# A change to a kernel

A Trainium2 kernel in raw Bass. Each change is traced through the code before it is run; then its result is given, and at the end why.

## The inputs

From the reference program:

~~~python
kernel_name = 'mk_gnn_resnorm_d4_gnn_r8_716dd4'
~~~

The reference program's inputs, by name, type and shape:

~~~text
x: float32 [6250, 64]
src: int32 [200000]
dst: int32 [200000]
edge_attr_128: float32 [200000, 128]
edge_attr_16: float32 [200000, 16]
edge_attr_64: float32 [200000, 64]
L0_gnn_W: float32 [64, 64]
L0_gnn_b: float32 [64]
L1_gnn_W1: float32 [64, 64]
L1_gnn_b1: float32 [64]
L1_gnn_W2: float32 [64, 64]
L1_gnn_b2: float32 [64]
L2_gnn_fc_w: float32 [128, 256]
L2_gnn_fc_b: float32 [128]
L2_gnn_bn1_w: float32 [128]
L2_gnn_bn1_b: float32 [128]
L2_gnn_bn2_w: float32 [64]
L2_gnn_bn2_b: float32 [64]
L3_gnn_We: float32 [2, 16, 64]
L3_gnn_be: float32 [2, 64]
L3_gnn_Wpre: float32 [2, 128, 64]
L3_gnn_bpre: float32 [2, 64]
L3_gnn_Wpost: float32 [2, 448, 64]
L3_gnn_bpost: float32 [2, 64]
L3_gnn_Wlin: float32 [2, 64, 64]
L3_gnn_blin: float32 [2, 64]
L3_gnn_gamma: float32 [2, 64]
L3_gnn_beta: float32 [2, 64]
~~~

## The kernel

This version passes the check below. Parts that the changes do not touch are left out, as marked.

~~~python
import concourse.bass as bass
from concourse import mybir
from contextlib import ExitStack
N, E, F = 6250, 200000, 64
P = 128
NT = -(-N // P)
NP = NT * P
LAST = N - (NT - 1) * P
J = 4
BLK = P * J
U = 4
NB = -(-(-(-(E // 2) // BLK)) // U) * U
H = NB * BLK
IT = NB // U
BASE1 = E - H
OVER = H - BASE1
BIG = 3e38
SOFT, GCN1, GCN2, STAT, MSG, PNA1, PNA2 = range(7)
GATHER = (SOFT, GCN1, GCN2, STAT, PNA1, PNA2)
SCANS = (SOFT, GCN1, GCN2, MSG, PNA1, PNA2)
PNA = (PNA1, PNA2)
UNITS = {SOFT: 3, GCN1: 1, GCN2: 1, MSG: 1, PNA1: 3, PNA2: 3}
GS = 4
GROUPS = [(a, min(a + GS, NT)) for a in range(0, NT, GS)]
NG = len(GROUPS)
class Ring:
    def __init__(self, sem, name, adds):
        self.sems = [sem(f"{name}{u}") for u in range(U)]
        self.adds, self.base, total = adds, {}, 0
        for p in range(7):
            self.base[p] = total
            total += adds.get(p, 0) * IT
    def done(self, engine, p, i, u, back=0):
        own = u >= back
        value = i * self.adds[p] + (self.base[p] + self.adds[p] * own)
        if not (isinstance(value, int) and value <= 0):
            engine.wait_ge(self.sems[u - back if own else u - back + U], value)
    def all_done(self, engine, p):
        for u in range(U):
            engine.wait_ge(self.sems[u], self.base[p] + IT * self.adds[p])
def gnn_kernel(nc, x, src, dst, ea128, ea16, ea64, W0, b0, W1, b1, W2, b2, fcw, fcb, bn1w, bn1b,
               bn2w, bn2b, We, be, Wpre, bpre, Wpost, bpost, Wlin, blin, gamma, beta, out):
    f32, bf16, i32, u16 = mybir.dt.float32, mybir.dt.bfloat16, mybir.dt.int32, mybir.dt.uint16
    ALU, ACT, AX = mybir.AluOpType, mybir.ActivationFunctionType, mybir.AxisListType
    dram = lambda name, shape, dt=f32: nc.dram_tensor(name, shape, dt, kind="Internal").ap()
    keep_d = dram("keep_d", (2, H), bf16)
    table_d = [dram(f"table_d{p}", (NP, F)) for p in range(4)]
    tsrc_d, tdst_d = dram("tsrc_d", (NP, 2 * F)), dram("tdst_d", (NP, 2 * F))
    runs1_d, runs3_d = dram("runs1_d", (2 * H, F)), dram("runs3_d", (2 * H, 3 * F))
    seed_d = dram("seed_d", (2 * H, 2 * F))
    total_d = dram("total_d", (NB, P, 2, BLK))
    ctx = ExitStack()
    with ctx:
        sb = lambda name, shape, dt=f32: ctx.enter_context(nc.sbuf_tensor(name, shape, dt))
        pb = lambda name, shape, dt=f32: ctx.enter_context(nc.psum_tensor(name, shape, dt))
        sem = lambda name: ctx.enter_context(nc.semaphore(name))
        ident, onesN = sb("ident", [P, P]), sb("onesN", [P, P])
        tri, ones = sb("tri", [P, P]), sb("ones", [P, P])
        valid = sb("valid", [P, 1])
        src_all = sb("src_all", [P, 2, NB, J], u16)
        dlo, dhi = sb("dlo", [P, 2, NB, J], bf16), sb("dhi", [P, 2, NB, J], bf16)
        iota = sb("iota", [P, P], bf16)
        idx_src = sb("idx_src", [P, U, 2 * J], i32)
        mid_i, mid_row = sb("mid_i", [2, 1], i32), sb("mid_row", [2, 2 * F])
        arena = sb("arena", [P, 2 * U * 2 * BLK])
        gat = arena[:, 0:U * 2 * BLK].rearrange("p (u j h c) -> p u j h c", u=U, j=J, h=2)
        seed = arena[:, U * 2 * BLK:2 * U * 2 * BLK].rearrange("p (u h j c) -> p u h j c", u=U, j=J, h=2)
        zbuf = arena[:, 0:U * 2 * BLK].rearrange("p (u n) -> p u n", u=U)
        ebuf = arena[:, U * 2 * BLK:2 * U * 2 * BLK].rearrange("p (u n) -> p u n", u=U)
        gat1 = arena[:, :].rearrange("p (u m) -> p u m", u=U)[:, :, 0:2 * J * F]
        attr = sb("attr", [P, 2, 2 * J * P])
        keep = sb("keep", [P, 2, 2 * BLK], bf16)
        neg, pos = sb("neg", [P, 2, 2 * BLK], bf16), sb("pos", [P, 2, 2 * BLK], bf16)
        res = sb("res", [P, 2, 3, BLK + 1])
        dif, expd = sb("dif", [P, 2, 2 * BLK]), sb("expd", [P, 2, 2 * BLK])
        eT = dif
        msg = dif[:, :, :].rearrange("p a (b n) -> p (a b) n", n=BLK)
        mex = sb("mex", [P, BLK])
        hot_lo = pos[:, :, :].rearrange("p s (n c) -> p s n c", c=P)
        hot_hi = sb("hot_hi", [P, 2, 2 * J, NT], bf16)
        obuf = sb("obuf", [P, 2, 2 * J * 3 * F])
        obuf_f = obuf[:, :, :].rearrange("p s n -> p (s n)")
        feat = sb("feat", [P, NT, 4 * F])
        xres, tab = sb("xres", [P, NT, F]), sb("tab", [P, NT, F])
        tmp, tmp2 = (arena[:, n * NT * F:(n + 1) * NT * F].rearrange("p (w c) -> p w c", c=F) for n in range(2))
        row0 = sb("row0", [P, 3 * F])
        cnt, pre, endf, flag, full, dinv, amp, mu, var = (
            sb(n, [P, NT]) for n in ("cnt", "pre", "endf", "flag", "full", "dinv", "amp", "mu", "var"))
        endi, starti = sb("endi", [P, NT], i32), sb("starti", [P, NT], i32)
        deglo, deghi = sb("deglo", [P, NT]), sb("deghi", [P, NT])
        aT = expd
        stats = feat[:, :, :].rearrange("p w c -> p (w c)")[:, 0:2 * NB * 6].rearrange("p (n k) -> p n k", k=6)
        agg2 = sb("agg2", [P, 2])
        bnsc, bnbi = sb("bnsc", [P, 2]), sb("bnbi", [P, 2])
        nrow = sb("nrow", [P, 4, F])
        col1 = sb("col1", [P, 4])
        w0T = sb("w0T", [F, F])
        w1s, w2s = sb("w1s", [F, F]), sb("w2s", [F, F])
        wdT, wsT, weT = sb("wdT", [F, P]), sb("wsT", [F, P]), sb("weT", [P, P])
        wtop, wbot = sb("wtop", [F, 2, F]), sb("wbot", [F, 2, F])
        weS, weST = sb("weS", [16, 2, F]), sb("weST", [F, 2, 16])
        cS = sb("cS", [16, 2, F])
        wblk = sb("wblk", [P, 2, J, P])
        wpost = obuf_f[:, 0:512].rearrange("p (l n c) -> p l n c", l=2, n=4)
        wpostT = obuf_f[0:F, 512:1536].rearrange("p (l n c) -> p l n c", l=2, n=4)
        wlin = sb("wlin", [F, 2, F])
        wcomb = sb("wcomb", [P, 2, 2, 2 * F])
        vecs = sb("vecs", [F, 2, 2])
        vecb = obuf_f[0:F, 1536:2048].rearrange("p (l n c) -> p l n c", l=2, n=2)
        fcraw, wraw0 = obuf_f[:, 2048:2304], obuf_f[0:F, 2304:2304 + F]
        B = {n: sb("B" + n, [P, k * F]) for n, k in (
            ("b0", 1), ("b1", 1), ("b2", 1), ("fcb", 2), ("bn2w", 1), ("bn2b", 1), ("bpre", 2),
            ("blin", 2), ("gamma", 2), ("beta", 2))}
        bnw_c, bnb_c = sb("bnw_c", [P, 2]), sb("bnb_c", [P, 2])
        pm = pb("pm", [P, 2, BLK])
        pt = pb("pt", [P, 3, BLK])
        pe_ = pb("pe_", [P, 2, BLK])
        ph = pb("ph", [P, BLK])
        one = lambda ps, k=1: {p: k for p in ps}
        ring = lambda name, adds: Ring(sem, name, adds)
        s_idx = ring("s_idx", one(GATHER))
        s_gat = ring("s_gat", one(GATHER, 2 * J * 16))
        s_att = ring("s_att", {SOFT: 32, STAT: 32, MSG: 64, PNA1: 32, PNA2: 32})
        s_kee = ring("s_kee", one((*SCANS, STAT), 32))
        s_neg = ring("s_neg", one((SOFT, *PNA)))
        s_eT = ring("s_eT", one((STAT, *PNA)))
        s_eC = ring("s_eC", one((STAT, *PNA)))
        s_col = ring("s_col", one(GATHER))
        s_zero_out = ring("s_zero_out", one((GCN1, GCN2), 16))
        s_sed = ring("s_sed", one((STAT,), 32))
        s_seT = ring("s_seT", one((STAT,)))
        s_cus = ring("s_cus", one(GATHER))
        s_hot = ring("s_hot", one((SOFT,)))
        s_hus = ring("s_hus", one((SOFT,)))
        s_dif = ring("s_dif", one((SOFT,)))
        s_exp = ring("s_exp", one((SOFT,)))
        s_abs = ring("s_abs", one((MSG,)))
        s_e1 = ring("s_e1", one((MSG,)))
        s_ln = ring("s_ln", one((MSG,)))
        s_sp = ring("s_sp", one((MSG,)))
        s_sg = ring("s_sg", one((MSG,)))
        s_res = ring("s_res", one((*SCANS, STAT)))
        s_row = ring("s_row", one(SCANS))
        s_rev = ring("s_rev", one(SCANS))
        s_out = ring("s_out", one((*SCANS, STAT), 16))
        s_lk = ring("s_lk", {SOFT: 3, MSG: 3, **one((GCN1, GCN2, STAT, *PNA), 0)})
        s_c, s_ld, s_w, s_wp, s_wc, s_wd = (sem(n) for n in ("s_c", "s_ld", "s_w", "s_wp", "s_wc", "s_wd"))
        s_kw, s_kd, s_dve, s_pre, s_zero = (sem(n) for n in ("s_kw", "s_kd", "s_dve", "s_pre", "s_zero"))
        s_h, s_cum, s_cnt, s_end, s_endg, s_r0, s_free = (sem(n) for n in (
            "s_h", "s_cum", "s_cnt", "s_end", "s_endg", "s_r0", "s_free"))
# ... lines 151 to 158 left out
        def feats(w, c):
            return feat[:, w, c * P:(c + 1) * P]
        ENDS = (SOFT, GCN1, GCN2, MSG, PNA1, PNA2)
        CALLS = [
# ... lines 163 to 168 left out
            (feats, P, 2, lambda c: wcomb[:, 0, c, :], 2 * F),
            (lambda w, c: feat[:, w, 0:F], F, 1, lambda c: wtop[:, 1, :], F),
            (feats, P, 2, lambda c: wcomb[:, 1, c, :], 2 * F),
        ]
        STEPS = [(k, g, c) for k, call in enumerate(CALLS) for g in range(NG) for c in range(call[2])]
        first_step = {k: next(n for n, s in enumerate(STEPS) if s[0] == k) for k in range(len(CALLS))}
        calls_before = {SOFT: 0, GCN1: 2, GCN2: 3, STAT: 5, MSG: 5, PNA1: 6, PNA2: 8}
        LOADED = 16 * (4 + 2 * 10 + 6 + 4 + 8 + 2)
        TABLE = {GCN1: 16, GCN2: 32, STAT: 64, PNA1: 80, PNA2: 96}
        SKIP = OVER % BLK
        assert OVER // BLK == 1
        wide = feat[:, :, :].rearrange("p w c -> p (w c)").bitcast(i32)
        EW = 2 * H // P
        cur_i, prev_i, src_i, dst_i, lo_i, hi_i = (wide[:, n * EW:(n + 1) * EW] for n in range(6))
        as_blocks = lambda a: a.rearrange("p (h b j) -> p h b j", h=2, j=J)
        flat = lambda a: a[:, :, :, :].rearrange("p h b j -> p (h b j)")
        keep_w = hot_lo[:, :, :, :].rearrange("p s n c -> p (s n c)")[:, 0:EW]
        blk = lambda i, u: i * U + u
        @block.sync
        def _(sp):
            nload = 0
            def load(o, i):
                nonlocal nload
                sp.dma_start(o, i).then_inc(s_ld, 16)
                nload += 1
            for h, e0 in ((0, 0), (1, BASE1)):
                for to, of in ((dst_i, dst), (src_i, src)):
                    sp.dma_start(as_blocks(to)[:, h, :, :], of[e0:e0 + H].rearrange("(b p j) -> p b j", p=P, j=J))\
                      .then_inc(s_pre, 16)
            half = H // P
# ... lines 199 to 216 left out
                load(vecs[:, l, 0:1], be[l, :].rearrange("(c a) -> c a", a=1))
                load(vecs[:, l, 1:2], bpost[l, :].rearrange("(c a) -> c a", a=1))
            for n, v in (("b0", b0), ("b1", b1), ("b2", b2), ("fcb", fcb), ("bn2w", bn2w), ("bn2b", bn2b)):
                load(B[n][:, :], v.rearrange("(a c) -> a c", a=1).broadcast_to([P, v.shape[0]]))
            for n, v in (("bpre", bpre), ("blin", blin), ("gamma", gamma), ("beta", beta)):
                load(B[n][:, :], v.rearrange("(a l) c -> a (l c)", a=1).broadcast_to([P, 2 * F]))
            for part in range(2):
                for h in range(2):
                    at = slice(h * F, h * F + F)
                    load(bnw_c[at, part:part + 1], bn1w[part * F:part * F + F].rearrange("(c a) -> c a", a=1))
                    load(bnb_c[at, part:part + 1], bn1b[part * F:part * F + F].rearrange("(c a) -> c a", a=1))
            sp.wait_ge(s_zero, 1)
            load(xres[:, 0:NT - 1, :], x[0:(NT - 1) * P, :].rearrange("(w p) c -> p w c", p=P))
            load(xres[0:LAST, NT - 1, :], x[(NT - 1) * P:N, :])
            assert nload * 16 == LOADED
            sp.wait_ge(s_wc, 1)
            for l in range(2):
                for j in range(J):
                    for h in range(2):
                        r = h * F + j * 16
                        sp.dma_start(wblk[r:r + 16, l, j, h * F:h * F + F], cS[:, l, :]).then_inc(s_wd, 16)
            sp.dma_start(mid_i[:, :], dst[H:H + 1].rearrange("(a n) -> a n", a=1).broadcast_to([2, 1])).then_inc(s_mi, 16)
            sp.wait_ge(s_kw, 1)
            for h in range(2):
                sp.dma_start(keep_d[h, :].rearrange("(p n) -> p n", p=P), keep_w[:, h * half:(h + 1) * half]).then_inc(s_kd, 16)
            sp.wait_ge(s_kd, 32)
            def attr_load(p, i, u):
                if p not in (SOFT, STAT, MSG, *PNA):
                    return
                (s_abs if p == MSG else s_col).done(sp, p, i, u, back=2)
                b = blk(i, u)
                for h, e0 in ((0, 0), (1, BASE1)):
                    rows = bass.ds(b * BLK + e0, BLK)
                    if p == SOFT:
                        to = attr[:, u % 2, 0:2 * J * F].rearrange("p (j h c) -> p j h c", j=J, h=2)[:, :, h, :]
                        of = ea64[rows, :].rearrange("(p j) c -> p j c", j=J)
                    elif p == STAT:
                        to = attr[:, u % 2, h * J * P:(h + 1) * J * P]
                        of = ea128[rows, :].rearrange("(p j) c -> p (j c)", j=J)
                    elif p in PNA:
                        to = attr[:, u % 2, h * F:h * F + F]
                        of = ea16[rows, :].rearrange("(p j) c -> p (j c)", j=J)
                    if p == MSG:
                        for part in range(2):
                            sp.dma_start(attr[h * F:h * F + F, u % 2, part * BLK:(part + 1) * BLK],
                                         total_d[bass.ds(b, 1), part * F:part * F + F, h, :]
                                         .rearrange("a c n -> (a c) n")).then_inc(s_att.sems[u], 16)
                    else:
                        sp.dma_start(to, of).then_inc(s_att.sems[u], 16)
            def seed_work(p, i, u):
                b = blk(i, u)
                if p in (GCN1, GCN2):
                    r0 = (0, H)[p == GCN2]
                    sp.dma_start(seed_d[bass.ds(b * BLK + r0, BLK), :].rearrange("(p j) c -> p (j c)", j=J),
                                 attr[:, 0, 0:J * 2 * F]).then_inc(s_zero_out.sems[u], 16)
                elif p == STAT:
                    s_seT.done(sp, p, i, u, back=U)
                    for h in range(2):
                        sp.dma_start(seed[:, u, h, :, :].rearrange("p j c -> p (j c)"),
                                     seed_d[bass.ds(b * BLK + h * H, BLK), :].rearrange("(p j) c -> p (j c)", j=J))\
                          .then_inc(s_sed.sems[u], 16)
            def mask_load(p, i, u):
                if u % 2:
                    return
                s_res.done(sp, p, i, u, back=U - 1)
                if p == STAT:
                    for h, to in enumerate((keep, neg)):
                        sp.dma_start(to[:, u // 2, :],
                                     keep_d[h:h + 1, bass.ds(blk(i, u) * BLK, 2 * BLK)].broadcast_to([P, 2 * BLK]))\
                          .then_inc(s_kee.sems[u], 16)
                    return
                for h in range(2):
                    sp.dma_start(keep[h * F:h * F + F, u // 2, :],
                                 keep_d[h:h + 1, bass.ds(blk(i, u) * BLK, 2 * BLK)].broadcast_to([F, 2 * BLK]))\
                      .then_inc(s_kee.sems[u], 16)
            ntab = 0
            for p in range(7):
                if p == GCN1:
                    sp.wait_ge(s_at0, 1)
                if p == STAT:
                    s_zero_out.all_done(sp, GCN2)
                    sp.wait_ge(s_td, 16 * 4)
                    sp.wait_ge(s_mid, 16)
                    sp.wait_ge(s_sc, 16 * NT)
                    sp.dma_start(seed_d[H + OVER:H + OVER + 1, :], mid_row[0:1, :]).then_inc(s_mi, 16)
                    sp.wait_ge(s_mi, 32)
                if p == MSG:
                    s_out.all_done(sp, STAT)
                for u in range(U):
                    mask_load(p, 0, u)
                    seed_work(p, 0, u)
                    attr_load(p, 0, u)
                with sp.Fori(1, IT) as i:
                    for u in range(U):
                        mask_load(p, i, u)
                        seed_work(p, i, u)
                        attr_load(p, i, u)
                if p == STAT:
                    s_out.all_done(sp, STAT)
                    sp.dma_start(eT[:, 0, 0:BLK - SKIP], total_d[OVER // BLK, :, 1, SKIP:BLK]).then_inc(s_t1, 16)
                    continue
                s_out.all_done(sp, p)
                r, k = (runs3_d, 3) if UNITS[p] == 3 else (runs1_d, 1)
                if p > 0:
                    sp.wait_ge(s_free, ENDS.index(p))
                sp.dma_start(row0[:, 0:k * F], r[H - 1:H, :].broadcast_to([P, k * F])).then_inc(s_r0, 16)
                if p == GCN2:
                    sp.wait_ge(s_tb, 3)
                    sp.dma_start(tsrc_d.rearrange("(w p) c -> p w c", p=P), feat[:, :, 0:2 * F]).then_inc(s_td, 16)
                    sp.wait_ge(s_tb, 4)
                    sp.dma_start(tdst_d.rearrange("(w p) c -> p w c", p=P), feat[:, :, 2 * F:4 * F]).then_inc(s_td, 16)
                elif p != PNA2:
                    n = {SOFT: 0, GCN1: 1, MSG: 2, PNA1: 3}[p]
                    sp.wait_ge(s_tb, {0: 1, 1: 2, 2: 5, 3: 6}[n])
                    sp.dma_start(table_d[n].rearrange("(w p) c -> p w c", p=P), tab[:, :, :]).then_inc(s_td, 16)
            sp.wait_ge(s_tb, 7)
# ... lines 333 to 336 left out
        def _(g):
# ... lines 338 to 351 left out
            def rows(p, i, u):
                s_idx.done(g, p, i, u)
                s_col.done(g, p, i, u, back=U)
                g.sem_inc(s_go, 1)
                table = {SOFT: x, GCN1: table_d[0], GCN2: table_d[1], STAT: tsrc_d,
                         PNA1: table_d[2], PNA2: table_d[3]}[p]
                for h in range(2):
                    for j in range(J):
                        to = gat[:, u, j, h, :] if p == STAT else gat1[:, u, (j * 2 + h) * F:(j * 2 + h + 1) * F]
                        idx = idx_src[:, u, h * J + j:h * J + j + 1]
                        g.indirect_dma_start(out=to, out_offset=None, in_=table,
                                             in_offset=bass.IndirectOffsetOnAxis(ap=idx, axis=0))\
                         .then_inc(s_gat.sems[u], 16)
            nend = 0
            for p in range(7):
                if p != MSG:
                    if p != SOFT:
                        g.wait_ge(s_td, TABLE[p])
                    if p == STAT:
                        g.wait_ge(s_mi, 16)
                        g.indirect_dma_start(out=mid_row[:, :], out_offset=None, in_=tdst_d,
                                             in_offset=bass.IndirectOffsetOnAxis(ap=mid_i[:, 0:1], axis=0)).then_inc(s_mid, 16)
                        for q in (GCN1, GCN2):
                            s_zero_out.all_done(g, q)
                        for w in range(NT):
                            g.indirect_dma_start(out=seed_d, out_offset=bass.IndirectOffsetOnAxis(ap=starti[:, w:w + 1], axis=0),
                                                 in_=feat[:, w, 2 * F:4 * F], in_offset=None,
                                                 bounds_check=2 * H - 1, oob_is_err=False).then_inc(s_sc, 16)
                    for u in range(U):
# ... lines 381 to 388 left out
                if p > 0:
                    g.wait_ge(s_free, ENDS.index(p))
                r, k = (runs3_d, 3) if UNITS[p] == 3 else (runs1_d, 1)
                for w in range(NT):
                    g.indirect_dma_start(out=feat[:, w, F:F + k * F], out_offset=None, in_=r,
                                         in_offset=bass.IndirectOffsetOnAxis(ap=endi[:, w:w + 1], axis=0))\
                     .then_inc(s_endg, 16)
        @block.tensor
        def _(pe):
# ... lines 398 to 400 left out
            def tp(o, i, k):
                return nc.tensor.transpose(o, i, ident[0:k, 0:k])
# ... lines 403 to 420 left out
            last.then_inc(s_w, 1)
            pe.wait_ge(s_wc, 1)
            pe.wait_ge(s_wd, 16 * 16)
            def turn_features(p, i, u):
                if p not in (STAT, *PNA):
                    return
                s_att.done(pe, p, i, u)
                s_eC.done(pe, p, i, u, back=1)
                if p == STAT:
                    for h in range(2):
                        for j in range(J):
                            last = nc.tensor.transpose(pe_[:, h, j:BLK:J], attr[:, u % 2, (h * J + j) * P:(h * J + j + 1) * P], ident[:, :])
                else:
                    last = nc.tensor.transpose(pe_[:, 0, 0:P], attr[:, u % 2, 0:P], ident[:, :])
                last.then_inc(s_eT.sems[u], 1)
            def columns(p, i, u):
# ... lines 437 to 439 left out
                s_gat.done(pe, p, i, u)
                s_cus.done(pe, p, i, u, back=2)
                if p == SOFT:
                    s_att.done(pe, p, i, u)
                if p in (STAT, *PNA):
                    s_eC.done(pe, p, i, u)
                if p == STAT:
                    for h in range(2):
                        to = (pm[:, h, :], pt[:, 1 + h, :])[s]
                        mm(to, weT[:, :], eT[:, s, h * BLK:(h + 1) * BLK], start=True, stop=False, skip_group_check=True)
                        for j in range(J):
                            last = mm(to[:, j:BLK:J], gat[:, u, j, h, :], ident[:, :],
                                      start=False, stop=True, skip_group_check=True)
                else:
                    for j in range(J):
                        to = pm[:, s, j:BLK:J]
                        if p == SOFT:
                            mm(to, attr[:, u % 2, j * P:(j + 1) * P], ident[:, :], start=True, stop=False, skip_group_check=True)
                        if p in PNA:
                            mm(to, wblk[:, PNA.index(p), j, :], eT[:, s, 0:P], start=True, stop=False, skip_group_check=True)
                        last = mm(to, gat1[:, u, j * P:(j + 1) * P], ident[:, :],
                                  start=(p in (GCN1, GCN2)), stop=True, skip_group_check=True)
                last.then_inc(s_col.sems[u], 1)
            def turn_seeds(p, i, u):
                if p != STAT:
                    return
                s_sed.done(pe, p, i, u)
                s_res.done(pe, p, i, u, back=1)
                for h in range(2):
                    for j in range(J):
                        last = nc.tensor.transpose((pt[:, 0, :], ph[:, :])[h][:, j:BLK:J], seed[:, u, h, j, :], ident[:, :])
                last.then_inc(s_seT.sems[u], 1)
            def turn_back(p, i, u):
# ... lines 473 to 480 left out
                s_res.done(pe, p, i, u)
                s_rev.done(pe, p, i, u, back=1)
                for k in range(UNITS[p]):
                    for j in range(J):
# ... lines 485 to 487 left out
            def small_product(n, o, w, v):
                pe.wait_ge(s_p2s, n)
                mm(o, w, v, start=True, stop=True).then_inc(s_p2d, 1)
            def node_matmuls(calls):
                steps = [n for n, s in enumerate(STEPS) if s[0] in calls]
                def turn(n):
                    k, gr, c = STEPS[n]
                    rows_, width = CALLS[k][0], CALLS[k][1]
                    if n == first_step[k]:
                        pe.wait_ge(s_in, k + 1)
                    if n >= 2:
                        pe.wait_ge(s_tc, n - 1)
                    a, z = GROUPS[gr]
                    for w in range(a, z):
                        last = nc.tensor.transpose(pe_[0:width, n % 2, (w - a) * P:(w - a + 1) * P], rows_(w, c), ident[:, :])
                    last.then_inc(s_tr, 1)
                def product(n):
                    k, gr, c = STEPS[n]
                    _, width, chunks, weight, cols = CALLS[k]
                    G = k * NG + gr
                    pe.wait_ge(s_tc, n + 1)
                    if c == 0 and G >= 2:
                        pe.wait_ge(s_po, G - 1)
                    a, z = GROUPS[gr]
                    for w in range(a, z):
                        last = mm(pm[:, G % 2, (w - a) * cols:(w - a + 1) * cols], aT[0:width, n % 2, (w - a) * P:(w - a + 1) * P],
                                  weight(c), start=(c == 0 and w == a), stop=(c == chunks - 1), skip_group_check=True)
                    last.then_inc(s_mm, 1)
                turn(steps[0])
                for n in steps:
                    if n + 1 <= steps[-1] and STEPS[n + 1][0] == STEPS[n][0]:
                        turn(n + 1)
                        product(n)
# ... lines 521 to 524 left out
            for p in range(7):
                if p == SOFT:
                    pe.wait_ge(s_wc, 2)
                    mm(ph[:, 0:NT], hot_lo[:, 1, 0, :], hot_hi[:, 1, 0, :], start=True, stop=False, skip_group_check=True).then_inc(s_h, 1)
                if p != SOFT:
# ... lines 530 to 534 left out
                def body(i, end):
                    for u in range(U):
                        nxt, nx2 = (i + (u + 1) // U, (u + 1) % U), (i + (u + 2) // U, (u + 2) % U)
                        if not (end and u + 1 >= U):
                            columns(p, *nxt)
                        if not (end and u + 2 >= U):
                            turn_features(p, *nx2)
                        if not (end and u + 1 >= U):
                            turn_seeds(p, *nxt)
                        turn_back(p, i, u)
# ... lines 545 to 577 left out
                elif p == PNA1:
# ... lines 579 to 581 left out
                    node_matmuls([7])
                elif p == PNA2:
                    node_matmuls([8])
                    small_product(7, ph[:, 0:F], onesN[:, :], nrow[:, 0, :])
                    small_product(8, ph[:, F:2 * F], onesN[:, :], nrow[:, 1, :])
        @block.scalar
        def _(act):
            A = nc.scalar.activation
            def masks(p, i, u):
                if p not in (SOFT, *PNA) or u % 2:
                    return
                v = u // 2
                s_kee.done(act, p, i, u)
                s_res.done(act, p, i, u, back=U - 1)
                if p in PNA:
                    A(pos[:, v, :], keep[:, v, :], ACT.Copy, scale=-BIG, bias=BIG)
                A(neg[:, v, :], keep[:, v, :], ACT.Copy, scale=BIG, bias=-BIG).then_inc(s_neg.sems[u], 1)
            def rows_out(p, i, u):
                s_row.done(act, p, i, u)
                s_out.done(act, p, i, u, back=2)
                K, s = UNITS[p], u % 2
                to = obuf[:, s, 0:2 * J * K * F]
                for k in range(K):
                    last = A(to.rearrange("p (h j k c) -> p k j h c", h=2, j=J, k=K)[:, k, :, :, :],
                             pt[:, k, :].rearrange("p (j h c) -> p j h c", j=J, h=2), ACT.Copy)
                last.then_inc(s_rev.sems[u], 1)
                s_rev.done(act, p, i, u)
                r = runs3_d if K == 3 else runs1_d
                act.dma_start(r.rearrange("(h n) c -> h n c", h=2)[:, bass.ds(blk(i, u) * BLK, BLK), :]
                              .rearrange("h (p j) c -> p h (j c)", j=J),
                              to.rearrange("p (h q) -> p h q", h=2)).then_inc(s_out.sems[u], 16)
            def features(p, i, u):
                s_eT.done(act, p, i, u)
                s_col.done(act, p, i, u, back=2)
                s = u % 2
                if p == STAT:
                    A(eT[:, s, :], pe_[:, :, :].rearrange("p h n -> p (h n)"), ACT.Copy).then_inc(s_eC.sems[u], 1)
                else:
                    A(eT[:, s, 0:P], pe_[:, 0, 0:P], ACT.Copy).then_inc(s_eC.sems[u], 1)
            def logs(i, u):
                s_abs.done(act, MSG, i, u)
                A(ebuf[:, u, :], ebuf[:, u, :], ACT.Exp, scale=-1.0).then_inc(s_e1.sems[u], 1)
                s_e1.done(act, MSG, i, u)
                A(ebuf[:, u, :], ebuf[:, u, :], ACT.Ln, bias=1.0).then_inc(s_ln.sems[u], 1)
            def gate(i, u):
                s_sp.done(act, MSG, i, u)
                A(zbuf[:, u, 0:BLK], zbuf[:, u, 0:BLK], ACT.Exp).then_inc(s_sg.sems[u], 1)
            def body(p, i, end):
                for u in range(U):
                    nxt, nx2 = (i + (u + 1) // U, (u + 1) % U), (i + (u + 2) // U, (u + 2) % U)
                    if p in (STAT, *PNA) and not (end and u + 2 >= U):
                        features(p, *nx2)
                    masks(p, i, u)
# ... lines 635 to 638 left out
                    if p == STAT:
                        s_cus.done(act, p, i, u)
                        act.dma_start(total_d[bass.ds(blk(i, u), 1), :, :, :].rearrange("a p h n -> (a p) (h n)"),
                                      expd[:, s, :]).then_inc(s_out.sems[u], 16)
                        continue
                    if p == MSG:
                        if not (end and u + 2 >= U):
                            logs(*nx2)
                        if not (end and u + 1 >= U):
                            gate(*nxt)
                        if u > 0:
                            rows_out(p, i, u - 1)
                        elif not (isinstance(i, int) and i == 0):
                            rows_out(p, i - 1, U - 1)
                        continue
                    rows_out(p, i, u)
            def node_copies(calls):
                for n, (k, gr, c) in enumerate(STEPS):
                    if k not in calls:
                        continue
                    act.wait_ge(s_tr, n + 1)
                    if n >= 2:
                        act.wait_ge(s_mm, n - 1)
                    width, cols = CALLS[k][1], (GROUPS[gr][1] - GROUPS[gr][0]) * P
                    A(aT[0:width, n % 2, 0:cols], pe_[0:width, n % 2, 0:cols], ACT.Copy).then_inc(s_tc, 1)
            asked = 0
            def small(o, i, f, **kw):
                nonlocal asked
                asked += 1
                act.wait_ge(s_a2s, asked)
                A(o, i, f, **kw).then_inc(s_a2d, 1)
            act.wait_ge(s_wc, 1)
            for p in range(7):
                if p in (STAT, *PNA):
                    features(p, 0, 0)
                    features(p, 0, 1)
                if p == MSG:
                    small(col1[:, 2:4], col1[:, 0:2], ACT.Sqrt)
                    act.wait_ge(s_wc, 3)
                    act.preload_act_table_set("natural_log_exp_and_others")
                    logs(0, 0)
# ... lines 680 to 701 left out
                elif p == MSG:
# ... lines 703 to 706 left out
                    node_copies([5])
                elif p == PNA1:
                    node_copies([6])
                    small(nrow[:, 2, :], nrow[:, 2, :], ACT.Sqrt)
                    node_copies([7])
                elif p == PNA2:
                    node_copies([8])
                    small(nrow[:, 2, :], nrow[:, 2, :], ACT.Sqrt)
                    small(var[:, :], var[:, :], ACT.Sqrt)
        @block.vector
        def _(dve):
            V = nc.vector
            TT, TS, STT, SCAN = V.tensor_tensor, V.tensor_scalar, V.scalar_tensor_tensor, V.tensor_tensor_scan
            chain = 0
            def link(ins):
                nonlocal chain
                chain += 1
                ins.then_inc(s_dve, 1)
                dve.wait_ge(s_dve, chain)
            asked = [0, 0]
            def ask_scalar():
                asked[0] += 1
                dve.sem_inc(s_a2s, 1)
                dve.wait_ge(s_a2d, asked[0])
            def ask_tensor():
                asked[1] += 1
                dve.sem_inc(s_p2s, 1)
                dve.wait_ge(s_p2d, asked[1])
# ... lines 735 to 748 left out
            def copy_indices(p, i, u, new):
                b = new
                last = TS(idx_src[:, u, :].rearrange("p (h j) -> p h j", h=2), src_all[:, :, bass.ds(b, 1), :].rearrange("p h a j -> p h (a j)"), 0.0, None, ALU.add)
                last.then_inc(s_idx.sems[u], 1)
            link(V.tensor_copy(flat(src_all), src_i))
# ... lines 754 to 767 left out
            for l in range(2):
                link(V.tensor_copy(wpostT[:, l, :, :].rearrange("c n q -> c (n q)"), pt[0:F, l, :]))
            dve.sem_inc(s_wp, 1)
            dve.wait_ge(s_w, 2)
            for l in range(2):
                for c in range(2):
                    for k in range(2):
                        link(V.tensor_copy(wcomb[:, l, c, k * F:(k + 1) * F], pe_[:, l, (2 * k + c) * F:(2 * k + c + 1) * F]))
                v = slice(l * F, l * F + F)
                link(TT(B["blin"][:, v], pe_[:, l, 4 * F:5 * F], B["blin"][:, v], ALU.add))
                link(TT(B["bpre"][:, v], pe_[:, l, 5 * F:6 * F], B["bpre"][:, v], ALU.add))
                link(V.tensor_copy(cS[:, l, :], pe_[0:16, l, 6 * F:7 * F]))
            dve.sem_inc(s_wc, 1)
            dve.wait_ge(s_kd, 32)
            for s in range(2):
                link(V.memset(hot_lo[:, s, 0, :], 0.0))
                link(V.memset(hot_hi[:, s, 0, :], 0.0))
            dve.sem_inc(s_wc, 1)
            dve.wait_ge(s_h, 1)
            def scan(p, u, k, mask, data, mul=False, low=False):
                s = u % 2
                return SCAN(res[:, s, k, 1:BLK + 1], mask, data, res[:, 1 - s, k, BLK:BLK + 1],
                            ALU.mult if mul else ALU.add, ALU.add if mul else ALU.min if low else ALU.max)
            def chained_on(p, i, u, n, ins):
                ins.then_inc(s_lk.sems[u], 1)
                dve.wait_ge(s_lk.sems[u], i * s_lk.adds[p] + (s_lk.base[p] + n))
            def scaled(i, u):
                s_att.done(dve, MSG, i, u)
                TS(zbuf[:, u, 0:BLK], attr[:, u % 2, 0:BLK], bnsc[:, 0:1], bnbi[:, 0:1], ALU.mult, ALU.add)
                chained_on(MSG, i, u, 1, TS(zbuf[:, u, BLK:], attr[:, u % 2, BLK:2 * BLK], bnsc[:, 1:2], bnbi[:, 1:2],
                                            ALU.mult, ALU.add))
                TS(ebuf[:, u, :].bitcast(i32), zbuf[:, u, :].bitcast(i32), 0x7fffffff, None, ALU.bitwise_and).then_inc(s_abs.sems[u], 1)
            def softplus(i, u):
                s_ln.done(dve, MSG, i, u)
                STT(zbuf[:, u, 0:BLK], zbuf[:, u, 0:BLK], 0.0, ebuf[:, u, 0:BLK], ALU.min, ALU.subtract).then_inc(s_sp.sems[u], 1)
                chained_on(MSG, i, u, 2, STT(msg[:, u, :], zbuf[:, u, BLK:], 0.0, ebuf[:, u, BLK:], ALU.max, ALU.add))
            def step(p, i, u, end):
                s, v, half = u % 2, u // 2, slice((u % 2) * BLK, (u % 2) * BLK + BLK)
                nlink = 0 if p != MSG else 2
                def chained(ins):
                    nonlocal nlink
                    nlink += 1
                    chained_on(p, i, u, nlink, ins)
                if p in GATHER:
                    s_col.done(dve, p, i, u)
                    if not end:
                        copy_indices(p, i, u, i * U + (u + U))
                if p == MSG:
                    if not (end and u + 2 >= U):
                        scaled(i + (u + 2) // U, (u + 2) % U)
                    if not (end and u + 1 >= U):
                        softplus(i + (u + 1) // U, (u + 1) % U)
                if p in SCANS:
                    s_row.done(dve, p, i, u, back=2)
                    s_res.done(dve, p, i, u, back=1)
                if p in (SOFT, *PNA):
                    s_neg.done(dve, p, i, u - u % 2)
                else:
                    s_kee.done(dve, p, i, u - u % 2)
                col = pm[:, s, :]
                if p in (GCN1, GCN2):
# ... lines 829 to 831 left out
                    dve.sem_inc(s_cus.sems[u], 1)
                elif p in PNA:
                    scan(p, u, 0, keep[:, v, half], col, mul=True)
                    scan(p, u, 1, pos[:, v, half], col, low=True)
# ... lines 836 to 838 left out
                elif p == SOFT:
                    V.tensor_copy(res[:, s, 0, 0:1], res[:, 1 - s, 0, BLK:BLK + 1])
                    chained(scan(p, u, 0, neg[:, v, half], col))
                    R = res[:, s, 0, 1:BLK + 1]
                    chained(TT(dif[:, s, 0:BLK], res[:, s, 0, 0:BLK], neg[:, v, half], ALU.add))
                    TT(dif[:, s, BLK:], col, R, ALU.subtract)
                    TT(dif[:, s, 0:BLK], dif[:, s, 0:BLK], R, ALU.subtract).then_inc(s_dif.sems[u], 1)
                    s_hus.done(dve, p, i, u, back=2)
                    for hot, part, n in ((hot_lo, dlo, P), (hot_hi, dhi, NT)):
                        last = TT(hot[:, s, :, :].rearrange("p (h j) c -> p h j c", h=2),
                                  part[:, :, bass.ds(i * U + u, 1), :].rearrange("p h a j -> p h (a j)").unsqueeze(3).broadcast_to([P, 2, J, n]),
                                  iota[:, 0:n].unsqueeze(1).unsqueeze(1).broadcast_to([P, 2, J, n]), ALU.is_equal)
                    last.then_inc(s_hot.sems[u], 1)
# ... lines 852 to 857 left out
                elif p == STAT:
                    s_res.done(dve, p, i, u, back=1)
                    s_seT.done(dve, p, i, u)
                    for h in range(2):
                        last = scan(p, u, h, (keep, neg)[h][:, v, half], (pt[:, 0, :], ph[:, :])[h], mul=True)
                    last.then_inc(s_res.sems[u], 1)
                    s_out.done(dve, p, i, u, back=2)
                    s_res.done(dve, p, i, u)
                    for h in range(2):
# ... lines 867 to 869 left out
                    for h in range(2):
                        V.bn_stats(stats[:, bass.ds(i * U + (u + h * NB), 1), :].rearrange("p a k -> p (a k)"),
                                   expd[:, s, h * BLK:(h + 1) * BLK])
                elif p == MSG:
                    s_sg.done(dve, p, i, u)
                    chained(TT(msg[:, u, :], msg[:, u, :], zbuf[:, u, 0:BLK], ALU.mult))
                    scan(p, u, 0, keep[:, v, half], msg[:, u, :], mul=True).then_inc(s_res.sems[u], 1)
            def edge_pass(p):
                link(V.memset(res[:, 1, :, BLK:BLK + 1], 0.0))
                if p in GATHER and p != SOFT:
                    for u in range(U):
                        copy_indices(p, 0, u, u)
# ... lines 882 to 894 left out
            by_f = lambda a: a.rearrange("p w c -> p c w")
            part = lambda k: feat[:, :, k * F:(k + 1) * F]
            def keep_valid(a):
                link(TS(a[:, NT - 1, :], a[:, NT - 1, :], valid[:, 0:1], None, ALU.mult))
            def layer_norm(a, t, o):
                link(V.reduce_sum(mu[:, :], a, axis=AX.X))
                link(TS(mu[:, :], mu[:, :], 1.0 / F, None, ALU.mult))
                link(TT(a, a, over_f(mu[:, :]), ALU.subtract))
                link(TT(t, a, a, ALU.mult))
                link(V.reduce_sum(var[:, :], t, axis=AX.X))
                link(TS(var[:, :], var[:, :], 1.0 / F, 1e-5, ALU.mult, ALU.add))
                ask_scalar()
                link(V.reciprocal(var[:, :], var[:, :]))
                link(TT(o, a, over_f(var[:, :]), ALU.mult))
# ... lines 909 to 924 left out
            def node_call(k, post):
                dve.sem_inc(s_in, 1)
                cols = CALLS[k][4]
                nstep = [n for n, s in enumerate(STEPS) if s[0] == k]
                for g, (a, z) in enumerate(GROUPS):
                    last = nstep[0] + (g + 1) * CALLS[k][2]
                    dve.wait_ge(s_mm, last)
                    G = k * NG + g
                    post(a, z, pm[:, G % 2, 0:(z - a) * cols].rearrange("p (n c) -> p n c", c=cols)).then_inc(s_po, 1)
                dve.wait_ge(s_po, (k + 1) * NG)
            def ends(p):
                n = ENDS.index(p) + 1
                dve.wait_ge(s_endg, n * NT * 16)
                dve.wait_ge(s_r0, n * 16)
            def whole_sum(k):
                link(TT(tmp[:, :, :], over_w(row0[:, 0:F]), over_f(flag[:, :]), ALU.mult))
                link(TT(part(k), part(k), tmp[:, :, :], ALU.add))
                link(TT(part(k), part(k), over_f(full[:, :]), ALU.mult))
            def table_free(p):
                if p in TABLE:
                    dve.wait_ge(s_td, TABLE[p])
# ... lines 946 to 1000 left out
            def extreme(k, op, sign):
                link(TS(mu[:, :], flag[:, :], 1.0, sign * BIG, ALU.subtract, ALU.mult))
                link(TT(tmp[:, :, :], over_w(row0[:, (k - 1) * F:k * F]), over_f(flag[:, :]), ALU.mult))
                link(TT(tmp[:, :, :], tmp[:, :, :], over_f(mu[:, :]), ALU.add))
            T, T2 = tmp[:, :, :], tmp2[:, :, :]
            X, TAB = xres[:, :, :], tab[:, :, :]
            edge_pass(SOFT)
            link(V.memset(attr[:, :, :], 0.0))
            dve.sem_inc(s_at0, 1)
            counts()
# ... lines 1011 to 1098 left out
                def post(a, z, o):
                    link(TT(tmp[:, a:z, :], o[:, :, F:2 * F], amp[:, a:z].unsqueeze(2).broadcast_to([P, z - a, F]), ALU.mult))
                    return TT(tmp[:, a:z, :], tmp[:, a:z, :], o[:, :, 0:F], ALU.add)
# ... lines 1102 to 1114 left out
_INS = ["x", "src", "dst", "edge_attr_128", "edge_attr_16", "edge_attr_64", "L0_gnn_W", "L0_gnn_b",
# ... lines 1116 to 1119 left out
def kernel(**inputs):
# ... lines 1121 to 1126 left out
    for name in _INS:
        a = _np.ascontiguousarray(inputs[name])
        arrays[f"in_{name}_dram"] = a
        args.append(nc.dram_tensor(f"in_{name}_dram", a.shape, _mybir.dt.from_np(a.dtype), kind="ExternalInput").ap())
    args.append(nc.dram_tensor("out_0_dram", (6250, 64), _mybir.dt.float32, kind="ExternalOutput").ap())
# ... lines 1132 to 1135 left out
~~~

## The check

Each version is built for the chip and then run in the instruction-level simulator with its race detector on. The run must end, and the outputs must be finite and agree with the reference within bounds. A version can fail by a data race, a semaphore race, a deadlock, NaN or inf, wrong values, a read of memory that it has not written, or a refusal by the build. The simulator fills memory that was never written with NaN and refuses most reads of bytes that still belong to an earlier tile. The race detector takes semaphore waits and drains, with what follows from them, as order. Queue order serves between TensorE's matmuls and transposes, except in the row-tile case below; on another engine it does not order a compute instruction's write after an earlier compute instruction's read, whatever the distance. It also counts as data races, when nothing orders them, two engines on one PSUM bank and 32-partition quadrant, reads included; two matmuls from different row tiles of one tiling mode into one bank and quadrant; and two Pool instructions in which different Q7 cores both read or both write the same 16 partitions, the cores being counted from each operand's start partition. A wait on an engine's compute instruction covers its earlier compute instructions. Most reads of SBUF or PSUM bytes last written under another tensor's name are refused, padding included.

## Change 1, to the kernel above

~~~diff
--- before.py
+++ after.py
@@ -62,6 +62,8 @@
         iota = sb("iota", [P, P], bf16)
         idx_src = sb("idx_src", [P, U, 2 * J], i32)
         mid_i, mid_row = sb("mid_i", [2, 1], i32), sb("mid_row", [2, 2 * F])
+        feat = sb("feat", [P, NT, 4 * F])
+        feat_f = feat[:, :, :].rearrange("p w c -> p (w c)")
         arena = sb("arena", [P, 2 * U * 2 * BLK])
         gat = arena[:, 0:U * 2 * BLK].rearrange("p (u j h c) -> p u j h c", u=U, j=J, h=2)
         seed = arena[:, U * 2 * BLK:2 * U * 2 * BLK].rearrange("p (u h j c) -> p u h j c", u=U, j=J, h=2)
@@ -74,13 +76,13 @@
         res = sb("res", [P, 2, 3, BLK + 1])
         dif, expd = sb("dif", [P, 2, 2 * BLK]), sb("expd", [P, 2, 2 * BLK])
         eT = dif
+        totals = feat_f[:, 0:U * 2 * BLK].rearrange("p (u n) -> p u n", u=U)
         msg = dif[:, :, :].rearrange("p a (b n) -> p (a b) n", n=BLK)
         mex = sb("mex", [P, BLK])
         hot_lo = pos[:, :, :].rearrange("p s (n c) -> p s n c", c=P)
         hot_hi = sb("hot_hi", [P, 2, 2 * J, NT], bf16)
         obuf = sb("obuf", [P, 2, 2 * J * 3 * F])
         obuf_f = obuf[:, :, :].rearrange("p s n -> p (s n)")
-        feat = sb("feat", [P, NT, 4 * F])
         xres, tab = sb("xres", [P, NT, F]), sb("tab", [P, NT, F])
         tmp, tmp2 = (arena[:, n * NT * F:(n + 1) * NT * F].rearrange("p (w c) -> p w c", c=F) for n in range(2))
         row0 = sb("row0", [P, 3 * F])
@@ -120,7 +122,7 @@
         ring = lambda name, adds: Ring(sem, name, adds)
         s_idx = ring("s_idx", one(GATHER))
         s_gat = ring("s_gat", one(GATHER, 2 * J * 16))
-        s_att = ring("s_att", {SOFT: 32, STAT: 32, MSG: 64, PNA1: 32, PNA2: 32})
+        s_att = ring("s_att", {SOFT: 32, STAT: 32, MSG: 32, PNA1: 32, PNA2: 32})
         s_kee = ring("s_kee", one((*SCANS, STAT), 32))
         s_neg = ring("s_neg", one((SOFT, *PNA)))
         s_eT = ring("s_eT", one((STAT, *PNA)))
@@ -241,10 +243,17 @@
                 sp.dma_start(keep_d[h, :].rearrange("(p n) -> p n", p=P), keep_w[:, h * half:(h + 1) * half]).then_inc(s_kd, 16)
             sp.wait_ge(s_kd, 32)
             def attr_load(p, i, u):
-                if p not in (SOFT, STAT, MSG, *PNA):
+                b = blk(i, u)
+                if p == MSG and u % 2 == 0:
+                    s_abs.done(sp, p, i, u, back=U - 1)
+                    for h in range(2):
+                        for part in range(2):
+                            sp.dma_start(totals[h * F:h * F + F, u:u + 2, part * BLK:(part + 1) * BLK],
+                                         total_d[bass.ds(b, 2), part * F:part * F + F, h, :]
+                                         .rearrange("a c n -> c a n")).then_inc(s_att.sems[u + part], 16)
+                if p not in (SOFT, STAT, *PNA):
                     return
-                (s_abs if p == MSG else s_col).done(sp, p, i, u, back=2)
-                b = blk(i, u)
+                s_col.done(sp, p, i, u, back=2)
                 for h, e0 in ((0, 0), (1, BASE1)):
                     rows = bass.ds(b * BLK + e0, BLK)
                     if p == SOFT:
@@ -256,13 +265,7 @@
                     elif p in PNA:
                         to = attr[:, u % 2, h * F:h * F + F]
                         of = ea16[rows, :].rearrange("(p j) c -> p (j c)", j=J)
-                    if p == MSG:
-                        for part in range(2):
-                            sp.dma_start(attr[h * F:h * F + F, u % 2, part * BLK:(part + 1) * BLK],
-                                         total_d[bass.ds(b, 1), part * F:part * F + F, h, :]
-                                         .rearrange("a c n -> (a c) n")).then_inc(s_att.sems[u], 16)
-                    else:
-                        sp.dma_start(to, of).then_inc(s_att.sems[u], 16)
+                    sp.dma_start(to, of).then_inc(s_att.sems[u], 16)
             def seed_work(p, i, u):
                 b = blk(i, u)
                 if p in (GCN1, GCN2):
@@ -302,6 +305,7 @@
                     sp.wait_ge(s_mi, 32)
                 if p == MSG:
                     s_out.all_done(sp, STAT)
+                    sp.wait_ge(s_wc, 3)
                 for u in range(U):
                     mask_load(p, 0, u)
                     seed_work(p, 0, u)
@@ -792,9 +796,10 @@
                 ins.then_inc(s_lk.sems[u], 1)
                 dve.wait_ge(s_lk.sems[u], i * s_lk.adds[p] + (s_lk.base[p] + n))
             def scaled(i, u):
-                s_att.done(dve, MSG, i, u)
-                TS(zbuf[:, u, 0:BLK], attr[:, u % 2, 0:BLK], bnsc[:, 0:1], bnbi[:, 0:1], ALU.mult, ALU.add)
-                chained_on(MSG, i, u, 1, TS(zbuf[:, u, BLK:], attr[:, u % 2, BLK:2 * BLK], bnsc[:, 1:2], bnbi[:, 1:2],
+                s_att.done(dve, MSG, i, u - u % 2)
+                s_att.done(dve, MSG, i, u - u % 2 + 1)
+                TS(zbuf[:, u, 0:BLK], totals[:, u, 0:BLK], bnsc[:, 0:1], bnbi[:, 0:1], ALU.mult, ALU.add)
+                chained_on(MSG, i, u, 1, TS(zbuf[:, u, BLK:], totals[:, u, BLK:2 * BLK], bnsc[:, 1:2], bnbi[:, 1:2],
                                             ALU.mult, ALU.add))
                 TS(ebuf[:, u, :].bitcast(i32), zbuf[:, u, :].bitcast(i32), 0x7fffffff, None, ALU.bitwise_and).then_inc(s_abs.sems[u], 1)
             def softplus(i, u):
~~~

### Trace

1. The diff, hunk by hunk.
 - `feat` is declared before `arena` instead of after `obuf`, with a flat view `feat_f`.
 - `totals = feat_f[:, 0:U*2*BLK]` is a new view [128, 4, 1024] in `feat`.
 - `s_att` adds for MSG go from 64 to 32.
 - `attr_load` gets an MSG branch on even u. It waits on `s_abs` with back=U-1 and issues four DMAs into `totals`, counted on `sems[u + part]`.
 - The old MSG branch into `attr` goes, and with it the wait on `s_abs` with back=2.
 - `sp.wait_ge(s_wc, 3)` is added before the MSG loads.
 - `scaled` waits on two `s_att` semaphores and reads `totals[:, u, ...]`.

2. Sizes. NT = 49, so `feat` has 49*256 = 12544 floats per partition, and `totals` takes flat 0 to 4095. The view fits. No tensor grows; only addresses move, by whole fp32 words. `feat` is now defined before the line that uses it, and its later users (`wide`, `stats`, `feats`) still come after. Nothing fails here.

3. Shapes of the new DMA. NB = 196, IT = 49. The destination `totals[h*F:h*F+F, u:u+2, part*BLK:(part+1)*BLK]` is [64, 2, 512]. The source `total_d[bass.ds(b, 2), part*F:part*F+F, h, :]` is [2, 64, 512], turned to [64, 2, 512]. Its last dim is contiguous. In SBUF the partitions come only from dim 0, as the Trainium skill's SBUF page demands; the slot dim steps 1024 elements within the row. At the last trip i=48, u=2, b=194 and the blocks are 194 and 195, inside 196. Channel part*64+c of half h lands on partition h*64+c, column part*512+n, the layout the old branch built in `attr`. Values agree.

4. Coverage. For one pair, h gives partitions 0–63 and 64–127, and part gives columns 0–511 and 512–1023. u=0 fills slots 0 and 1; u=2 fills 2 and 3. Every byte that `scaled` reads is written under the tensor `feat`.

5. Do the counts match? On even u each part sends two DMAs (h=0,1) of 16: 32 on `sems[u]` and 32 on `sems[u+1]`. Over u=0 and u=2, each of the four semaphores gets 32 per i, which is the declared adds. Over MSG this is 49*32 = 1568 each. The PNA1 base is formed from the same dictionary, so PNA waits keep their meaning.

6. Is one semaphore enough to say that a slot has landed? Slot u holds part 0 counted on `sems[u0]` and part 1 on `sems[u0+1]`, with u0 = u - u%2. A wait on `sems[u0]` alone would not cover all of part 1. `scaled` has both `s_att.done(dve, MSG, i, u - u % 2)` and the `+ 1` line. At i=0 they ask base+32 on each; at i=20, base+672; at i=48, base+1568. Only both DMAs' full increments reach each value, as the DMA page requires, provided the next pair's increments are held back.

7. Are they held back? For u=0, `done(..., back=3)`: own is false, the semaphore is index 1, the value i. That is `s_abs` of (i-1, 1). For u=2 it is index 3, value i: (i-1, 3). At i=0 the value is integer 0 and no wait is issued, which is right for empty slots. At i=48, u=0, `s_abs.sems[1] >= 48` means that `scaled(47, 1)` has finished. `s_abs` is incremented by the third TS, after `chained_on` waited for the second; the first TS and `scaled(47, 0)` are earlier on the same engine and are covered. So slots 0 and 1 were read, and both `s_att` waits were passed, before the refill. Neither a slot race nor a semaphore race remains.

8. Can the wider group deadlock? `step(i-1, 2)` calls `scaled(i, 0)`, which needs pair (i, 0). The sync queue reaches it after `mask_load(i, 0)`, which waits on `s_res` of (i-1, 1), and after `s_abs` of (i-1, 1). Both precede step (i-1, 2). `step(i, 0)` calls `scaled(i, 2)`, which needs pair (i, 2). That follows `s_res` of (i-1, 3) and `s_abs` of (i-1, 3), both before step (i, 0). At i=0, u=2, `s_res` asks only its MSG base, reached when STAT ends. At the tail, `not (end and u + 2 >= U)` stops further calls. No cycle appears.

9. Does `totals` destroy live data in `feat`? `stats` covers flat 0 to 2351 and lies under `totals`. It is filled by `bn_stats` in STAT and reduced afterwards to `bnsc` and `bnbi`. The new wait for `s_wc` 3 is meant to cover this. The first two increments are printed in the prelude; the third is in left-out vector lines. On the scalar side `act.wait_ge(s_wc, 3)` follows `small(col1[:, 2:4], ..., ACT.Sqrt)` and precedes `logs(0, 0)`, so its place before the first MSG `scaled` is consistent with the end of the batch-norm arithmetic. The exact line is not visible.

10. Could the new wait itself hang? The sync work needed after STAT is the `s_t1` DMA into `eT`, issued before the `continue`, thus before the new wait. The MSG mask loads come later now, but only MSG scans read them. On the visible lines nothing before the third increment asks for them.

11. Other old users of `feat`. `tsrc_d` and `tdst_d` are stored from it; sync waits `s_td` 64 before STAT. The seed scatter reads `feat[:, w, 2*F:4*F]`; sync waits `s_sc` 16*NT before STAT. Both are over before MSG. Could a node feature kept in `feat` through MSG be lost? Rows w = 0 to 8 and part of 9 were already overwritten by `stats`, so no feature over all nodes could have survived there; `totals` extends this to row 15 after the same stage. The region to 4095 holds no use visible between STAT and the end of MSG.

12. The other side: end gathers write `feat[:, w, F:2*F]` after MSG. They read `runs1_d`, whose completion is `s_out` of MSG; the exact gpsimd wait is left out. `s_out` follows `s_rev`, `s_row` and `s_res`, and the last scan follows all `scaled` reads. The landings were themselves observed by the vector waits. Vector writes to `feat` later come after `chained_on` waits that cover the reads.

13. Source ordering: `total_d` is written by scalar-queue DMAs, and `s_out.all_done(sp, STAT)` stands before the loads. Removed traffic: `attr` has no MSG writer or reader now. PNA1 loads refill all 128 columns used, after `s_col` with back=2, which at i=0 asks for the end of STAT for u=0 and u=1. The transposes reading `attr` precede those products on TensorE. Closed.

14. Weighing: nothing found fails. The riskiest access is the first MSG DMA into `totals` over `stats`, closed by `sp.wait_ge(s_wc, 3)` as far as the printed scalar sequence shows. The refill is closed by `s_abs.done(sp, p, i, u, back=U - 1)` and the split counting by the pair of waits in `scaled`. The forecast is a pass, with the remaining doubt in the unseen vector lines around the third `s_wc` increment.

Verdict before the run: it passes the check (chance of passing: 84 in 100).

### Result

The version passed the check.

## Why change 1 passed

A near version deadlocked:

~~~text
DeadlockException: Deadlock detected!
simulate(): machine quiescent with 8 timeline(s) still parked — deadlock:
  Core 0: PE waits for SP, SP waits for PE.
  The program has branches, so an instruction said to be still to come may never run.
  Core 0: PE is stuck at I-5658 (EventSemaphore, just before kernel.py:438): s_att1 (Sem109) is 3168 and must be >= 6304. SP I-748 (DMACopy, kernel.py:268) would add 16, but comes 15 instructions after I-702, where SP is stuck; 5 more instructions would add to it.
[cut]
~~~

From that version to this one:

~~~diff
--- before.py
+++ after.py
@@ -123,5 +123,5 @@
         s_idx = ring("s_idx", one(GATHER))
         s_gat = ring("s_gat", one(GATHER, 2 * J * 16))
-        s_att = ring("s_att", {SOFT: 32, STAT: 32, MSG: 64, PNA1: 32, PNA2: 32})
+        s_att = ring("s_att", {SOFT: 32, STAT: 32, MSG: 32, PNA1: 32, PNA2: 32})
         s_kee = ring("s_kee", one((*SCANS, STAT), 32))
         s_neg = ring("s_neg", one((SOFT, *PNA)))
@@ -251,5 +251,5 @@
                             sp.dma_start(totals[h * F:h * F + F, u:u + 2, part * BLK:(part + 1) * BLK],
                                          total_d[bass.ds(b, 2), part * F:part * F + F, h, :]
-                                         .rearrange("a c n -> c a n")).then_inc(s_att.sems[u], 16)
+                                         .rearrange("a c n -> c a n")).then_inc(s_att.sems[u + part], 16)
                 if p not in (SOFT, STAT, *PNA):
                     return
@@ -798,4 +798,5 @@
             def scaled(i, u):
                 s_att.done(dve, MSG, i, u - u % 2)
+                s_att.done(dve, MSG, i, u - u % 2 + 1)
                 TS(zbuf[:, u, 0:BLK], totals[:, u, 0:BLK], bnsc[:, 0:1], bnbi[:, 0:1], ALU.mult, ALU.add)
                 chained_on(MSG, i, u, 1, TS(zbuf[:, u, BLK:], totals[:, u, BLK:2 * BLK], bnsc[:, 1:2], bnbi[:, 1:2],
~~~

The easiest place to break is the odd `s_att` semaphores. MSG now loads only on even u, yet the `Ring` bases assume that every semaphore gains the declared adds on each trip. Here `.then_inc(s_att.sems[u + part], 16)` gives each of the four semaphores two DMAs per trip, 32, which matches `MSG: 32`. The PNA1 base is then 1568 + 1568 + 1568 = 4704, and its first wait asks 4736.

The near version put all four DMAs on `s_att.sems[u]` with u even and declared `MSG: 64`. `s_att1` gained nothing in MSG, while its PNA1 base became 1568 + 1568 + 3136 = 6272, so the first PNA1 wait asked 6304. The message shows exactly that. Its 3168 is 3136 from SOFT and STAT plus 32 from the first PNA1 load. PE waits for the attribute load, and SP stops at I-702 waiting for PE, likely in `s_col.done(sp, p, i, u, back=2)`.

Splitting the parts makes the second wait in `scaled` necessary, because a slot's two column halves are now counted on two semaphores. The rule that decides the case comes from the code: `base` adds the same total for every u. That a DMA has landed only at its full 16 comes from the Trainium skill's DMA page.

On a chip. No chip run of this version is shown, and a pass in the simulator leaves that open.

The trace in hindsight. The forecast was right. Step 5 decided it: 32 per trip on each of the four semaphores, 1568 over MSG, and PNA1 waits that keep their meaning. The near version's message confirms that accounting from the other side. Step 6 rightly requires the second wait, and step 7 closes slot reuse. Steps 9, 10 and 12 rest partly on left-out lines: the place of the third `s_wc` increment, the batch-norm reduction and the gpsimd wait before the end gathers. The pass settles in the simulator that `totals` over `stats` raises no race and no wrong value there, and that the added `sp.wait_ge(s_wc, 3)` does not hang.

To carry over. When loads for several slots are merged and issued on only some trips, add up the increments on each semaphore of the ring separately over the whole pass, and compare them with the declared adds that set the next pass's base. Then check that the consumer's waits, with what follows from them, cover every semaphore that counts part of its data.
